# Attention phase: head normalization reworked on VectorE, with the residual add moved to GpSimd and its buffer doubled

A Trainium2 kernel in raw Bass, reviewed for correctness before it was run.

## The reference

~~~python
import numpy as np
import jax
import jax.numpy as jnp
def _softmax(x, axis=-1):
    return jax.nn.softmax(x, axis=axis)
def _gelu(x):
    return jax.nn.gelu(x, approximate=True)
def _silu(x):
    return jax.nn.silu(x)
def _sigmoid(x):
    return jax.nn.sigmoid(x)
def _layernorm(x, axis=-1, eps=1e-05):
    m = jnp.mean(x, axis=axis, keepdims=True)
    v = jnp.var(x, axis=axis, keepdims=True)
    return (x - m) / jnp.sqrt(v + eps)
def _scatter_add(tgt, idx, src, axis=0):
    return tgt.at[idx].add(src)
def _segment_sum(src, seg, n):
    return jax.ops.segment_sum(src, seg, n)
kernel_name = 'mk_adaln_d1_jaxref_r4_fb3e24'
def setup_inputs(seed: int=0):
    np.random.seed(seed)
    _w = jnp.asarray
    def _L0_attn_setup():
        import jax, jax.numpy as jnp
        import numpy as np
        HIDDEN = 512
        N_HEADS = 16
        HEAD_DIM = HIDDEN // N_HEADS
        ROTARY_DIM = 32
        ROPE_BASE = 10000.0
        NEG_INF = -10000.0
        def _rope_cos_sin(seqlen, dtype):
            inv_freq = 1.0 / ROPE_BASE ** (jnp.arange(0, ROTARY_DIM, 2, dtype=jnp.float32) / ROTARY_DIM)
            t = jnp.arange(seqlen, dtype=jnp.float32)
            freqs = jnp.outer(t, inv_freq)
            return (jnp.cos(freqs).astype(dtype), jnp.sin(freqs).astype(dtype))
        def _apply_rotary(u, cos, sin):
            u_rot, u_pass = (u[..., :ROTARY_DIM], u[..., ROTARY_DIM:])
            u1, u2 = (u_rot[..., :ROTARY_DIM // 2], u_rot[..., ROTARY_DIM // 2:])
            c = cos[None, :, None, :]
            s = sin[None, :, None, :]
            rot = jnp.concatenate([u1 * c - u2 * s, u1 * s + u2 * c], axis=-1)
            return jnp.concatenate([rot, u_pass], axis=-1)
        key = jax.random.key(seed)
        k1, k2, k3 = jax.random.split(key, 3)
        x = jax.random.normal(k1, (2, 512, HIDDEN), dtype=jnp.float32)
        Wqkv_w = jax.random.normal(k2, (3 * HIDDEN, HIDDEN), dtype=jnp.float32) * (1.0 / np.sqrt(HIDDEN))
        Wqkv_b = jax.random.normal(k3, (3 * HIDDEN,), dtype=jnp.float32) * 0.01
        return {'x': x, 'Wqkv_w': Wqkv_w, 'Wqkv_b': Wqkv_b}
    _L0_attn_in = _L0_attn_setup()
    def _L0_ffn_setup():
        import jax, jax.numpy as jnp
        import numpy as np
        HIDDEN = 512
        NUM_EXPERTS = 32
        TOP_K = 4
        MOE_INTER = 192
        GROUP = 2
        NUM_CHUNK = NUM_EXPERTS // GROUP
        CHUNK_INTER = 128
        SMALL_SCALE = 0.05
        def _routing(x2d, gate_w):
            logits = x2d @ gate_w.T
            rw = jax.nn.softmax(logits.astype(jnp.float32), axis=-1)
            scores = jax.nn.sigmoid(logits.astype(jnp.float32))
            _, sel = jax.lax.top_k(scores, TOP_K)
            w = jnp.take_along_axis(rw, sel, axis=-1)
            w = w / w.sum(axis=-1, keepdims=True)
            return (w.astype(x2d.dtype), sel)
        def _moe(x2d, Wg, Wu, Wd, cw):
            g = jnp.einsum('th,ehi->eti', x2d, Wg)
            u = jnp.einsum('th,ehi->eti', x2d, Wu)
            a = jax.nn.silu(g) * u * cw.T[:, :, None]
            return jnp.einsum('eti,eih->th', a, Wd)
        key = jax.random.key(seed)
        ks = jax.random.split(key, 8)
        s = 0.02
        B, S = (2, 512)
        return {'hidden_states': jax.random.normal(ks[0], (B, S, HIDDEN), jnp.float32), 'gate_w': jax.random.normal(ks[1], (NUM_EXPERTS, HIDDEN), jnp.float32) * s, 'Wg': jax.random.normal(ks[2], (NUM_EXPERTS, HIDDEN, MOE_INTER), jnp.float32) * s, 'Wu': jax.random.normal(ks[3], (NUM_EXPERTS, HIDDEN, MOE_INTER), jnp.float32) * s, 'Wd': jax.random.normal(ks[4], (NUM_EXPERTS, MOE_INTER, HIDDEN), jnp.float32) * s, 'cWg': jax.random.normal(ks[5], (NUM_CHUNK, HIDDEN, CHUNK_INTER), jnp.float32) * s, 'cWu': jax.random.normal(ks[6], (NUM_CHUNK, HIDDEN, CHUNK_INTER), jnp.float32) * s, 'cWd': jax.random.normal(ks[7], (NUM_CHUNK, CHUNK_INTER, HIDDEN), jnp.float32) * s}
    _L0_ffn_in = _L0_ffn_setup()
    _L0_c = _w((lambda *s: np.random.randn(*s).astype(np.float32) * 0.05)(1, 512))
    _L0_wmod = _w((lambda *s: np.random.randn(*s).astype(np.float32) * 0.05)(512, 6 * 512) * 512 ** (-0.5))
    _d = {'L0_attn_x': _L0_attn_in['x'], 'L0_attn_Wqkv_w': _L0_attn_in['Wqkv_w'], 'L0_attn_Wqkv_b': _L0_attn_in['Wqkv_b'], 'L0_ffn_gate_w': _L0_ffn_in['gate_w'], 'L0_ffn_Wg': _L0_ffn_in['Wg'], 'L0_ffn_Wu': _L0_ffn_in['Wu'], 'L0_ffn_Wd': _L0_ffn_in['Wd'], 'L0_ffn_cWg': _L0_ffn_in['cWg'], 'L0_ffn_cWu': _L0_ffn_in['cWu'], 'L0_ffn_cWd': _L0_ffn_in['cWd'], 'L0_c': _L0_c, 'L0_wmod': _L0_wmod}
    _x0 = _d['L0_attn_x']
    _d['L0_attn_x'] = jax.random.normal(jax.random.fold_in(jax.random.key(seed), 1), (1, 2048, 512), dtype=_x0.dtype)
    del _x0
    return _d
def reference(L0_attn_x, L0_attn_Wqkv_w, L0_attn_Wqkv_b, L0_ffn_gate_w, L0_ffn_Wg, L0_ffn_Wu, L0_ffn_Wd, L0_ffn_cWg, L0_ffn_cWu, L0_ffn_cWd, L0_c, L0_wmod):
    def _L0_attn_ref(x, Wqkv_w, Wqkv_b):
        import jax, jax.numpy as jnp
        import numpy as np
        HIDDEN = 512
        N_HEADS = 16
        HEAD_DIM = HIDDEN // N_HEADS
        ROTARY_DIM = 32
        ROPE_BASE = 10000.0
        NEG_INF = -10000.0
        def _rope_cos_sin(seqlen, dtype):
            inv_freq = 1.0 / ROPE_BASE ** (jnp.arange(0, ROTARY_DIM, 2, dtype=jnp.float32) / ROTARY_DIM)
            t = jnp.arange(seqlen, dtype=jnp.float32)
            freqs = jnp.outer(t, inv_freq)
            return (jnp.cos(freqs).astype(dtype), jnp.sin(freqs).astype(dtype))
        def _apply_rotary(u, cos, sin):
            u_rot, u_pass = (u[..., :ROTARY_DIM], u[..., ROTARY_DIM:])
            u1, u2 = (u_rot[..., :ROTARY_DIM // 2], u_rot[..., ROTARY_DIM // 2:])
            c = cos[None, :, None, :]
            s = sin[None, :, None, :]
            rot = jnp.concatenate([u1 * c - u2 * s, u1 * s + u2 * c], axis=-1)
            return jnp.concatenate([rot, u_pass], axis=-1)
        B, S, _ = x.shape
        qkv = jnp.einsum('bse,oe->bso', x, Wqkv_w) + Wqkv_b
        qkv = qkv.reshape(B, S, 3, N_HEADS, HEAD_DIM)
        cos, sin = _rope_cos_sin(S, x.dtype)
        q = _apply_rotary(qkv[:, :, 0], cos, sin)
        k = _apply_rotary(qkv[:, :, 1], cos, sin)
        v = qkv[:, :, 2]
        scale = 1.0 / np.sqrt(HEAD_DIM)
        scores = jnp.einsum('bthd,bshd->bhts', q, k * scale)
        causal_mask = jnp.triu(jnp.full((S, S), NEG_INF, dtype=scores.dtype), 1)
        scores = scores + causal_mask
        attn = jax.nn.softmax(scores, axis=-1)
        out = jnp.einsum('bhts,bshd->bthd', attn, v)
        return out.reshape(B, S, N_HEADS * HEAD_DIM)
    def _L0_ffn_ref(hidden_states, gate_w, Wg, Wu, Wd, cWg, cWu, cWd):
        import jax, jax.numpy as jnp
        import numpy as np
        HIDDEN = 512
        NUM_EXPERTS = 32
        TOP_K = 4
        MOE_INTER = 192
        GROUP = 2
        NUM_CHUNK = NUM_EXPERTS // GROUP
        CHUNK_INTER = 128
        SMALL_SCALE = 0.05
        def _routing(x2d, gate_w):
            logits = x2d @ gate_w.T
            rw = jax.nn.softmax(logits.astype(jnp.float32), axis=-1)
            scores = jax.nn.sigmoid(logits.astype(jnp.float32))
            _, sel = jax.lax.top_k(scores, TOP_K)
            w = jnp.take_along_axis(rw, sel, axis=-1)
            w = w / w.sum(axis=-1, keepdims=True)
            return (w.astype(x2d.dtype), sel)
        def _moe(x2d, Wg, Wu, Wd, cw):
            g = jnp.einsum('th,ehi->eti', x2d, Wg)
            u = jnp.einsum('th,ehi->eti', x2d, Wu)
            a = jax.nn.silu(g) * u * cw.T[:, :, None]
            return jnp.einsum('eti,eih->th', a, Wd)
        B, S, H = hidden_states.shape
        T = B * S
        x = hidden_states.reshape(T, H)
        w, sel = _routing(x, gate_w)
        rows = jnp.arange(T)[:, None]
        cw_large = jnp.zeros((T, NUM_EXPERTS), x.dtype).at[rows, sel].add(w)
        cw_small = jnp.zeros((T, NUM_CHUNK), x.dtype).at[rows, sel // GROUP].add(w)
        large = _moe(x, Wg, Wu, Wd, cw_large)
        small = _moe(x, cWg, cWu, cWd, cw_small)
        return (large + SMALL_SCALE * small).reshape(B, S, H)
    x = L0_attn_x
    mod = (_silu(L0_c) @ L0_wmod).reshape(L0_c.shape[0], 6, 1, -1)
    sa, ca, ga, sb, cb, gb = (mod[:, 0], mod[:, 1], mod[:, 2], mod[:, 3], mod[:, 4], mod[:, 5])
    ga = (2 * (ga >= 0) - 1) * jnp.maximum(jnp.abs(ga), 0.25)
    gb = (2 * (gb >= 0) - 1) * jnp.maximum(jnp.abs(gb), 0.25)
    h = _layernorm(x, axis=-1) * (1 + ca) + sa
    x = x + ga * _L0_attn_ref(h, L0_attn_Wqkv_w, L0_attn_Wqkv_b)
    h = _layernorm(x, axis=-1) * (1 + cb) + sb
    x = x + gb * _L0_ffn_ref(h, L0_ffn_gate_w, L0_ffn_Wg, L0_ffn_Wu, L0_ffn_Wd, L0_ffn_cWg, L0_ffn_cWu, L0_ffn_cWd)
    return x
_drawn_inputs = setup_inputs
def setup_inputs(seed=0):
    import zlib
    import numpy as np
    out = dict(_drawn_inputs(seed))
    spreads = {}
    factors = {'L0_attn_Wqkv_b': 8.0,
     'L0_ffn_gate_w': 8.0,
     'L0_ffn_Wg': 8.0,
     'L0_ffn_Wu': 8.0,
     'L0_ffn_Wd': 8.0,
     'L0_ffn_cWg': 8.0,
     'L0_ffn_cWu': 8.0,
     'L0_ffn_cWd': 8.0}
    for name, (base, spread) in spreads.items():
        noise = np.random.default_rng([zlib.crc32(name.encode()), seed]).standard_normal(out[name].shape)
        drawn = base * np.exp(spread * noise) if base else spread * noise
        out[name] = jnp.asarray(drawn.astype(out[name].dtype))
    for name, factor in factors.items():
        out[name] = (out[name] * factor).astype(out[name].dtype)
    return out
~~~

## The kernel before

This version passed the check below.

Parts that the change does not touch are left out, as marked.

~~~python
from contextlib import ExitStack
import numpy as np
import concourse.bass as bass
from concourse import mybir
F32 = mybir.dt.float32
F32R = mybir.dt.float32r
F16 = mybir.dt.float16
I32 = mybir.dt.int32
U32 = mybir.dt.uint32
ALU = mybir.AluOpType
ACT = mybir.ActivationFunctionType
AX = mybir.AxisListType
P = 128
T, D = 2048, 512
H, DH = 16, 32
KT = D // P
TT = T // P
CH = 512
NCH = T // CH
EPS = 1e-5
GROUPS_1, GROUPS_2 = (0, 1, 2), (3, 4, 5)
SWAP = [(i + DH // 2) % DH for i in range(DH)]
# ... lines 23 to 48 left out
def modulation_and_projection(nc, d, keep):
    with ExitStack() as ctx:
        sb = lambda name, shape, dt=F32: ctx.enter_context(nc.sbuf_tensor(name, shape, dt))
        sem = lambda name: ctx.enter_context(nc.semaphore(name))
        pb = lambda name: ctx.enter_context(nc.psum_tensor(name, [P, CH], F32))
# ... lines 54 to 109 left out
        JOBS = 8
        block = ctx.enter_context(nc.Block())
        @block.sync
        def _(sp):
# ... lines 114 to 116 left out
            sp.dma_start(wmod[:, 0], wm[0]).then_inc(s_wmod[0], 16)
            sp.dma_start(x_all[:, 0:4], xs[0]).then_inc(s_x0, 16)
            sp.dma_start(wmod[:, 1], wm[1]).then_inc(s_wmod[1], 16)
            sp.dma_start(b_qk[:, :], d["b_qk"]).then_inc(s_bias, 16)
# ... lines 121 to 124 left out
            for r in range(4):
                sp.dma_start(cos_t[DH * r:DH * r + DH, :], d["cos"]).then_inc(s_tab, 16)
                sp.dma_start(sin_t[DH * r:DH * r + DH, :], d["sin"]).then_inc(s_tab, 16)
            for c in range(1, NCH):
                sp.dma_start(x_all[:, 4 * c:4 * c + 4], xs[c]).then_inc(s_x, 16)
            sp.dma_start(wmod[:, 2], wm[2]).then_inc(s_wmod[2], 16)
            with sp.Fori(0, NCH) as c:
                for j in range(JOBS):
                    s, o = divmod(j, KT)
                    rows = slice(o * P, (o + 1) * P)
                    sp.wait_ge(s_hi, c * JOBS + j + 1)
                    sp.dma_start(d["qk_parts"][0, s, rows, bass.ds(c * CH, CH)], part_hi[:, j % 2].bitcast(F32)).then_inc(s_store[j % 2], 16)
                    sp.wait_ge(s_lo, c * JOBS + j + 1)
                    sp.dma_start(d["qk_parts"][1, s, rows, bass.ds(c * CH, CH)], part_lo[:, j % 2].bitcast(F32)).then_inc(s_store[j % 2], 16)
            for b in range(2):
                sp.wait_ge(s_store[b], NCH * JOBS * 16)
        @block.gpsimd
        def _(pool):
            nc.gpsimd.memset(ident[:, :], 0.0).then_inc(s_const, 1)
            pool.wait_ge(s_const, 1)
            nc.gpsimd.affine_select(out=ident[:, :], in_=ident[:, :], compare_op=ALU.not_equal, fill=1.0,
                                    base=0, pattern=[[-1, P]], channel_multiplier=1).then_inc(s_const, 1)
            nc.gpsimd.memset(v_all[:, :, :, DH:DH + 1], 1.0).then_inc(s_const, 1)
            nc.gpsimd.memset(eps_col[:, :], EPS).then_inc(s_const, 1)
            pool.wait_ge(s_silu, 1)
            nc.gpsimd.tensor_copy(silu_cb[:, :, :], silu_c[:, :].unsqueeze(2).to_broadcast([P, KT, P])).then_inc(s_sb, 1)
            pool.wait_ge(s_tab, 16 * 8)
            with pool.Fori(0, NCH) as c:
                for j in range(JOBS):
                    wait_apart(pool, s_bi, c * JOBS + j + 1, s_tab)
                    if j >= 2:
                        pool.wait_ge(s_rot, c * JOBS + j - 1)
                    nc.gpsimd.tensor_tensor(by_cos[:, j % 2], biased[:, j % 2], cos_t[:, bass.ds(c * CH, CH)],
                                            ALU.mult).then_inc(s_cos, 1)
                pool.wait_ge(s_rot, c * JOBS + JOBS)
        @block.scalar
        def _(act):
# ... lines 162 to 197 left out
        def _(dve):
            def ln(c, first):
                if not first:
                    dve.wait_ge(s_x, (NCH - 1) * 16)
                for t in range(4):
                    nc.vector.bn_stats(stats[:, t], x_all[:, bass.ds(c * 4 + t, 1)].rearrange("p o n -> p (o n)")).then_inc(s_st, 1)
                wait_apart(dve, s_st, c * 4 + 4, s_x0)
                for t in range(4):
# ... lines 206 to 214 left out
            def mod_part(i):
                dve.wait_ge(s_mod, i + 1)
                nc.vector.tensor_scalar(mod_col[:, i], pm[i][:, 0:KT], float(i), None,
                                        ALU.add).then_inc(s_modc, 1)
            def chunk(c, last):
                for j in range(JOBS):
# ... lines 221 to 226 left out
                    nc.vector.tensor_tensor(swapped[:, j % 2], swapped[:, j % 2], sin_t[:, bass.ds(c * CH, CH)],
                                            ALU.mult).then_inc(s_sw2, 1)
                    dve.wait_ge(s_sw2, n + 1)
                    dve.wait_ge(s_cos, n + 1)
# ... lines 231 to 233 left out
                    nc.vector.tensor_tensor(rotated[:, j % 2], by_cos[:, j % 2], swapped[:, j % 2],
                                            ALU.add).then_inc(s_rot, 1)
                    dve.wait_ge(s_hi, n + 1)
                    if j >= 2:
# ... lines 238 to 242 left out
                for t in range(4):
                    dve.wait_ge(s_pj, c * 12 + JOBS + t + 1)
                    nc.vector.tensor_tensor(v_all[:, bass.ds(c * 4 + t, 1), :, 0:DH].rearrange("p o h w -> p (o h) w"),
                                            pj[t % 4][:, :].rearrange("p (h w) -> p h w", w=DH),
                                            b_v[:, :].rearrange("p (h w) -> p h w", w=DH), ALU.add).then_inc(s_v, 1)
            dve.wait_ge(s_x0, 16)
            ln(0, True)
# ... lines 250 to 305 left out
PAIRS = H // 2
BLK = 2 * NCH
QK_ROWS = 3 * DH
MASK = -56576.0
def block_pairs():
    return [(h, c, kt) for h in range(2) for c in range(NCH) for kt in range(0, 4 * c + 4, 2)]
def first_query(c, kt):
    return 0 if c == 0 and kt == 1 else max(0, (kt - 4 * c) * P)
def pv_until(k):
# ... lines 315 to 317 left out
SLOTS = block_pairs()
UNITS = max_units()
LAST_OF_CHUNK = [n for n, (i, c, _) in enumerate(UNITS) if i % 4 == 3 and c == i // 4]
N_S = len(SLOTS)
N_BLK = 2 * N_S
KEEP_P = 8
PV_LAG = 2
TURN_LAG = 4
UNIT_FROM, UNIT_TO = 5, N_S - 3
# ... lines 327 to 332 left out
ITEMS = max_items()
N_I = len(ITEMS)
ROWS_ITEM = [ITEMS.index(("rows", cq)) for cq in range(NCH)]
def items_of(slot):
    last = [N_I - 1] if slot == N_S - 1 else []
    span = UNIT_TO - UNIT_FROM + 1
    return [y for y in range(N_I - 1) if UNIT_FROM + y * span // (N_I - 1) == slot] + last
def ended_chunk(slot):
    h, c, kt = SLOTS[slot]
    return NCH * h + c if kt == 4 * c + 2 else None
def attention(nc, d, keep):
    with ExitStack() as ctx:
        sb = lambda name, shape, dt=F32: ctx.enter_context(nc.sbuf_tensor(name, shape, dt))
        sem = lambda name: ctx.enter_context(nc.semaphore(name))
        pb = lambda name, shape: ctx.enter_context(nc.psum_tensor(name, shape, F32))
        ident, v_all, x_all, gate_row, mod_col, silu_c, silu_cb = (
            keep[n] for n in ("ident", "v_all", "x_all", "gate_row", "mod_col", "silu_c", "silu_cb"))
        rows = QK_ROWS + 2
        q_st = [[sb(f"q_st{b}{h}", [rows, T], F32R) for h in range(2)] for b in range(2)]
        k_st = [[sb(f"k_st{b}{h}", [rows, T], F32R) for h in range(2)] for b in range(2)]
        v_h = [sb(f"v_h{h}", [P, TT, DH + 1]) for h in range(2)]
        probs = sb("probs", [P, KEEP_P, CH])
        o_t = sb("o_t", [P, 2, CH])
        wmod = sb("wmod_late", [P, 3, KT, D])
        floor_t = sb("floor_t2", [P, 2, D])
        ident16 = sb("ident16", [P, P], F16)
        mask16 = sb("mask16", [P, P], F16)
        max_part = sb("max_part", [P, 2, TT, NCH])
        max_q = sb("max_q", [P, 2, 4])
        neg_hi = sb("neg_hi", [P, 2, 4], F32R)
        neg_cols = sb("neg_cols", [P, 2, 2, 4])
        neg_rows = sb("neg_rows", [16, 2, P], F32R)
        o_sum = sb("o_sum", [P, 4, DH + 1])
        rden = sb("rden", [P, 4])
        out_h = sb("out_h", [P, 4, DH])
        s_bank = pb("s_bank", [P, 2, CH])
        m_bank = pb("m_bank", [P, 2, 2, CH])
        o_bank = pb("o_bank", [P, 2, CH])
        s_cst = sem("constants_set2")
        s_zero = sem("o_bank_zeroed")
        s_lead = [[sem(f"stack{b}{h}_leading_loaded") for h in range(2)] for b in range(2)]
        s_ones = sem("ones_of_k_set")
        s_ld = [[sem(f"stack{b}{h}_loaded") for h in range(2)] for b in range(2)]
        s_vh = sem("v_head_copied")
        s_max = sem("max_scores_done")
        s_red = sem("max_reduced")
        s_mq = sem("max_of_chunk_done")
        s_nh = sem("neg_hi_done")
        s_nc = sem("neg_cols_done")
        s_mrow = [sem(f"neg_rows{c}_placed") for c in range(NCH)]
        s_s = sem("scores_done")
        s_exp = sem("exp_done")
        s_mask = sem("probs_masked")
        s_pv = sem("pv_done")
        s_oe = sem("o_t_copied")
        s_comb = sem("o_turned")
        s_half = sem("even_half_copied")
        s_sum = sem("halves_added")
        s_rd = sem("denominator_done")
        s_norm = sem("normalized")
        s_og = sem("output_gated")
        s_x2 = sem("x_added")
        s_wmod = sem("wmod_late_loaded")
        s_mod = sem("mod_done2")
        s_modc = sem("mod_copied2")
        s_flo = sem("gate_floor2")
        block = ctx.enter_context(nc.Block())
        MASKED = [n for n, (h, c, kt) in enumerate(SLOTS) if kt >= 4 * c]
        @block.sync
        def _(sp):
            parts = d["qk_parts"]
            def load(pair, b, h, leading=(True, False)):
                order = [(0, 0), (0, 1), (1, 0)] if h == 0 else [(0, 1), (0, 0), (1, 0)]
                src = bass.ds((pair * 2 + h) * DH, DH)
                for lead in leading:
                    for r, (qp, kp) in enumerate(order):
                        if ((qp, kp) == (0, 0)) == lead:
                            done = (s_lead if lead else s_ld)[b][h]
                            rows = slice(r * DH, (r + 1) * DH)
                            sp.dma_start(q_st[b][h][rows, :].bitcast(F32), parts[qp, 0, src, :]).then_inc(done, 16)
                            sp.dma_start(k_st[b][h][rows, :].bitcast(F32), parts[kp, 1, src, :]).then_inc(done, 16)
            def place_max(pair, b, cq):
                sp.wait_ge(s_red, pair * N_I + ROWS_ITEM[cq] + 1)
                for h in range(2):
                    for part in range(2):
                        r = h * 8 + part * 4
                        sp.dma_start(q_st[b][h][QK_ROWS + part:QK_ROWS + part + 1, cq * CH:(cq + 1) * CH].bitcast(F32),
                                     neg_rows[r:r + 4, cq % 2, :].bitcast(F32)).then_inc(s_mrow[cq], 16)
            def step(it, s, more):
# ... lines 422 to 424 left out
                if more:
                    sp.wait_ge(s_s, st * N_BLK + N_BLK // 2)
                    load(st + 2, s, 0)
                place_max(st + 1, 1 - s, 2)
                place_max(st + 1, 1 - s, 3)
                if more:
                    sp.wait_ge(s_s, st * N_BLK + N_BLK)
                    load(st + 2, s, 1)
            for leading in ((True,), (False,)):
# ... lines 434 to 439 left out
            for cq in range(NCH):
                place_max(0, 0, cq)
            with sp.Fori(0, PAIRS // 2 - 1) as it:
                for s in range(2):
                    step(it, s, True)
            step(PAIRS // 2 - 1, 0, False)
            for c in range(NCH):
                sp.wait_ge(s_mrow[c], PAIRS * 64)
        @block.gpsimd
        def _(pool):
            def copy_v(head, h):
                nc.gpsimd.tensor_copy(v_h[h][:, :, :], v_all[:, :, bass.ds(head, 1), :].rearrange("p t o w -> p t (o w)")
                                      ).then_inc(s_vh, 1)
            nc.gpsimd.memset(ident16[:, :], 0.0).then_inc(s_cst, 1)
            nc.gpsimd.memset(mask16[:, :], 0.0).then_inc(s_cst, 1)
            pool.wait_ge(s_cst, 2)
            nc.gpsimd.affine_select(out=ident16[:, :], in_=ident16[:, :], compare_op=ALU.not_equal, fill=1.0,
                                    base=0, pattern=[[-1, P]], channel_multiplier=1).then_inc(s_cst, 1)
            nc.gpsimd.affine_select(out=mask16[:, :], in_=mask16[:, :], compare_op=ALU.is_ge, fill=MASK,
                                    base=0, pattern=[[-1, P]], channel_multiplier=1).then_inc(s_cst, 1)
            pool.wait_ge(s_cst, 4)
            for b in range(2):
                for h in range(2):
                    nc.gpsimd.memset(k_st[b][h][QK_ROWS:QK_ROWS + 2, :].bitcast(F32), 1.0).then_inc(s_ones, 1)
            pool.wait_ge(s_ones, 4)
            for h in range(2):
                copy_v(h, h)
            def step(st, first, last):
                for n in MASKED:
                    h, c, kt = SLOTS[n]
                    for j in range(2):
                        blk = 2 * n + j
                        wait_apart(pool, s_exp, st * N_BLK + blk + 1, s_cst)
                        q0 = first_query(c, kt + j)
                        w = (kt + j - 4 * c) * P + P - q0
                        tile = probs[:, blk % KEEP_P, q0:q0 + w]
                        nc.gpsimd.affine_select(out=tile, in_=tile, compare_op=ALU.is_ge, fill=0.0,
                                                base=P - w, pattern=[[1, w]], channel_multiplier=-1).then_inc(s_mask, 1)
                    if c == 0 and kt == 2:
                        if h == 0 and not first:
                            wait_apart(pool, s_pv, st * N_BLK, s_cst)
                            copy_v(2 * st + 1, 1)
                        if h == 1 and not last:
                            wait_apart(pool, s_pv, st * N_BLK + N_BLK // 2, s_cst)
                            copy_v(2 * st + 2, 0)
            step(0, True, False)
            with pool.Fori(0, PAIRS // 2 - 1) as it:
                for s in range(2):
                    step(2 * it + 1 + s, False, False)
            step(PAIRS - 1, False, True)
        @block.scalar
        def _(act):
            def copy_o(st, k, first):
                act.wait_ge(s_pv, st * N_BLK + pv_until(k))
                if not (first and k < 2):
                    act.wait_ge(s_comb, 8 * st + k - 1)
                nc.scalar.activation(o_t[:, k % 2], o_bank[:, k % 2], ACT.Copy).then_inc(s_oe, 1)
            def step(st, first, last):
                for n in range(N_S):
                    h, c, kt = SLOTS[n]
                    for j in range(2):
                        blk = 2 * n + j
                        act.wait_ge(s_s, st * N_BLK + blk + 1)
                        if not (first and blk < KEEP_P):
                            act.wait_ge(s_pv, st * N_BLK + blk - KEEP_P + 1)
                        q0 = first_query(c, kt + j)
                        nc.scalar.activation(probs[:, blk % KEEP_P, q0:], s_bank[:, blk % 2, q0:], ACT.Exp,
                                             scale=DH ** -0.5).then_inc(s_exp, 1)
                    if n >= PV_LAG and ended_chunk(n - PV_LAG) is not None:
                        copy_o(st, ended_chunk(n - PV_LAG), first)
                    if n == PV_LAG - 1 and not first:
                        copy_o(st - 1, 2 * NCH - 1, False)
# ... lines 512 to 520 left out
        def _(dve):
# ... lines 522 to 524 left out
                nc.vector.tensor_reduce(max_part[:, :, i, c], m_bank[:, y % 2, :, 0:w], AX.X, ALU.max).then_inc(s_red, 1)
            def max_of_chunk(pair, cq):
                m = pair * NCH + cq
                dve.wait_ge(s_red, pair * N_I + ITEMS.index(("unit", LAST_OF_CHUNK[cq])) + 1)
                nc.vector.tensor_reduce(max_q[:, :, :], max_part[:, :, 4 * cq:4 * cq + 4, 0:cq + 1], AX.X,
                                        ALU.max).then_inc(s_mq, 1)
                dve.wait_ge(s_mq, m + 1)
                nc.vector.tensor_scalar(neg_hi[:, :, :], max_q[:, :, :], -1.0, None, ALU.mult).then_inc(s_nh, 1)
                dve.wait_ge(s_nh, m + 1)
                nc.vector.tensor_copy(neg_cols[:, :, 0], neg_hi[:, :, :]).then_inc(s_nc, 1)
                nc.vector.scalar_tensor_tensor(neg_cols[:, :, 1], max_q[:, :, :], -1.0, neg_hi[:, :, :], ALU.mult,
                                               ALU.subtract).then_inc(s_nc, 1)
            def copy_rows(pair, y, cq, first):
                dve.wait_ge(s_max, pair * N_I + y + 1)
                if cq >= 2:
                    dve.wait_ge(s_mrow[cq - 2], (pair + 1) * 64)
                elif not first:
                    dve.wait_ge(s_mrow[cq + 2], pair * 64)
                nc.vector.tensor_copy(neg_rows[:, cq % 2], m_bank[0:16, y % 2, 0, 0:P]).then_inc(s_red, 1)
            def item(pair, y, first):
                what, arg = ITEMS[y]
                if what == "rows":
                    copy_rows(pair, y, arg, first)
                else:
                    reduce_unit(pair, y, arg)
                    if arg in LAST_OF_CHUNK:
                        max_of_chunk(pair, LAST_OF_CHUNK.index(arg))
            def normalize(st, k, head):
                h, c = divmod(k, 4)
                dve.wait_ge(s_comb, 8 * st + k + 1)
                o = o_bank[:, k % 2].rearrange("p (i half w) -> p i half w", i=4, half=2)
                nc.vector.tensor_copy(o_sum[:, :, :], o[:, :, 0, 0:DH + 1]).then_inc(s_half, 1)
                dve.wait_ge(s_half, 8 * st + k + 1)
                nc.vector.tensor_tensor(o_sum[:, :, :], o_sum[:, :, :], o[:, :, 1, 0:DH + 1], ALU.add).then_inc(s_sum, 1)
                dve.wait_ge(s_sum, 8 * st + k + 1)
                nc.vector.reciprocal(rden[:, :], o_sum[:, :, DH]).then_inc(s_rd, 1)
                dve.wait_ge(s_rd, 8 * st + k + 1)
                nc.vector.tensor_tensor(out_h[:, :, :], o_sum[:, :, 0:DH], rden[:, :].unsqueeze(2).to_broadcast([P, 4, DH]),
                                        ALU.mult).then_inc(s_norm, 1)
                dve.wait_ge(s_norm, 8 * st + k + 1)
                cols = bass.ds(head * DH, DH)
                nc.vector.tensor_tensor(out_h[:, :, :], out_h[:, :, :], gate_row[:, 0:1, cols].to_broadcast([P, 4, DH]),
                                        ALU.mult).then_inc(s_og, 1)
                dve.wait_ge(s_og, 8 * st + k + 1)
                nc.vector.tensor_tensor(x_all[:, 4 * c:4 * c + 4, cols], x_all[:, 4 * c:4 * c + 4, cols], out_h[:, :, :],
                                        ALU.add).then_inc(s_x2, 1)
                dve.wait_ge(s_x2, 8 * st + k + 1)
            nc.vector.memset(o_bank[:, :, :], 0.0).then_inc(s_zero, 1)
            for y in range(N_I):
                item(0, y, True)
            for i in range(2):
                dve.wait_ge(s_mod, i + 1)
                nc.vector.tensor_scalar(mod_col[:, 2 + i], s_bank[:, i, 0:KT], float(i), None, ALU.add).then_inc(s_modc, 1)
            dve.wait_ge(s_mod, 3)
            gate_floor(nc, dve, gate_row[:, 1], o_bank[:, 1], floor_t, s_flo, 0)
            def step(st, first, last):
                for what, arg in timeline(first, last):
                    if what == "item":
                        item(st + 1, arg, False)
                    elif what == "turn":
                        normalize(st, arg, 2 * st + arg // NCH)
                    elif what == "turn before":
                        normalize(st - 1, arg, 2 * st - 2 + arg // NCH)
            step(0, True, False)
            with dve.Fori(0, PAIRS // 2 - 1) as it:
                for s in range(2):
                    step(2 * it + 1 + s, False, False)
            step(PAIRS - 1, False, True)
        @block.tensor
        def _(pe):
            def unit(pair, b, y, u):
                i, c, w = UNITS[u]
                last = None
                diagonal = c == i // 4
                for h in range(2):
                    r = slice(h * DH, (h + 1) * DH)
                    last = nc.tensor.matmul(m_bank[:, y % 2, h, 0:w], q_st[b][h][r, i * P:(i + 1) * P],
                                            k_st[b][h][r, c * CH:c * CH + w], start=True, stop=True)
                if diagonal:
                    for h in range(2):
                        last = nc.tensor.matmul(m_bank[:, y % 2, h, w - P:w], ident16[:, :], mask16[:, :],
                                                start=False, stop=True, skip_group_check=True)
                last.then_inc(s_max, 1)
            def item(pair, b, y, first):
                if not (first and y < 2):
                    pe.wait_ge(s_red, pair * N_I + y - 1)
                what, arg = ITEMS[y]
                if what == "unit":
                    unit(pair, b, y, arg)
                else:
                    pe.wait_ge(s_nc, 2 * (pair * NCH + arg) + 2)
                    nc.tensor.transpose(m_bank[0:16, y % 2, 0, 0:P], neg_cols[:, :, :, :].rearrange("p h s i -> p (h s i)"),
                                        ident[:, :]).then_inc(s_max, 1)
            def scores(st, s, n, first):
                h, c, kt = SLOTS[n]
                for j in range(2):
                    blk = 2 * n + j
                    if not (first and blk < 2):
                        pe.wait_ge(s_exp, st * N_BLK + blk - 1)
                    q0 = first_query(c, kt + j)
                    nc.tensor.matmul(s_bank[:, blk % 2, q0:], k_st[s][h][:, (kt + j) * P:(kt + j + 1) * P],
                                     q_st[s][h][:, c * CH + q0:(c + 1) * CH], start=True, stop=True).then_inc(s_s, 1)
            def pv(st, n, first):
                h, c, kt = SLOTS[n]
                k = NCH * h + c
                masked = len([m for m in MASKED if m <= n])
                if kt >= 4 * c:
                    pe.wait_ge(s_mask, st * 2 * len(MASKED) + 2 * masked)
                else:
                    pe.wait_ge(s_exp, st * N_BLK + 2 * n + 2)
                if kt == 0:
                    if c == 0:
# ... lines 637 to 641 left out
                for j in range(2):
                    q0 = first_query(c, kt + j)
                    last = nc.tensor.matmul(o_bank[64 * j:64 * j + DH + 1, k % 2, q0:], v_h[h][:, kt + j, :],
                                            probs[:, (2 * n + j) % KEEP_P, q0:], start=(kt == 0), stop=(kt == 4 * c + 2))
                    last.then_inc(s_pv, 1)
            def turn(st, k):
                pe.wait_ge(s_oe, 8 * st + k + 1)
                for i in range(4):
                    last = nc.tensor.transpose(o_bank[:, k % 2, i * P:(i + 1) * P], o_t[:, k % 2, i * P:(i + 1) * P], ident[:, :])
                last.then_inc(s_comb, 1)
            pe.wait_ge(s_cst, 4)
            for h in range(2):
                pe.wait_ge(s_lead[0][h], 32)
# ... lines 655 to 714 left out
E_N, TOP = 32, 4
SLOT_TILE = 320
SUBS = [(0, P), (P, P), (2 * P, SLOT_TILE - 2 * P)]
REGION = -(-T // SLOT_TILE) * SLOT_TILE
N_MORE = REGION // SLOT_TILE - 1
CHUNKS = E_N // 2
ALL_SLOTS = E_N * REGION
PAIRS_MAX = CHUNKS + T * TOP // SLOT_TILE
LISTED = CHUNKS + E_N
ROWS = T * TOP
I_BIG, I_SMALL = 192, 128
I_REST = I_BIG - P
GU_COLS = 2 * I_BIG
SATURATED = 16.6355
def weight_buffers(nc, ctx):
    sb = lambda name, shape: ctx.enter_context(nc.sbuf_tensor(name, shape, F32))
    sem = lambda name: ctx.enter_context(nc.semaphore(name))
# ... lines 732 to 740 left out
def load_expert(eng, d, keep, e, b):
    eng.dma_start(keep["w_gu"][b][:, :, :], d["w_gu"][bass.ds(e, 1)].rearrange("o (k p) n -> p (o k) n", p=P)
                  ).then_inc(keep["w_gu_loaded"][b], 16)
    w_d, loaded = keep["w_d"][b], keep["w_d_loaded"][b]
    eng.dma_start(w_d[:, 0, :], d["w_d"][bass.ds(e, 1), 0:P].rearrange("o p n -> p (o n)")).then_inc(loaded, 16)
    for rows in (slice(0, I_REST), slice(I_REST, 2 * I_REST)):
        eng.dma_start(w_d[rows, 1, :], d["w_d"][bass.ds(e, 1), P:I_BIG].rearrange("o p n -> p (o n)")).then_inc(loaded, 16)
def load_chunk(eng, d, keep, c):
    eng.dma_start(keep["c_gu"][:, :, :], d["w_gu_s"][bass.ds(c, 1)].rearrange("o (k p) n -> p (o k) n", p=P)
# ... lines 750 to 752 left out
def route(nc, d, keep):
    with ExitStack() as ctx:
        sb = lambda name, shape, dt=F32: ctx.enter_context(nc.sbuf_tensor(name, shape, dt))
        sem = lambda name: ctx.enter_context(nc.semaphore(name))
        pb = lambda name, shape: ctx.enter_context(nc.psum_tensor(name, shape, F32))
# ... lines 758 to 835 left out
        def _(sp):
            sp.dma_start(gate_w[:, :, :], d["gate_t"].rearrange("(k p) e -> p k e", p=P)).then_inc(s_gw, 16)
            for b in range(2):
                load_expert(sp, d, keep, b, b)
                if b == 0:
                    load_chunk(sp, d, keep, 0)
            sp.wait_ge(s_cst, 5)
            n = P * 5
            full = ALL_SLOTS // n
# ... lines 845 to 861 left out
        @block.gpsimd
        def _(pool):
            nc.gpsimd.iota(blank[:, :], [[0, 5], [1, P]], base=ROWS, channel_multiplier=0).then_inc(s_cst, 1)
            nc.gpsimd.memset(zero_rows[:, :], 0.0).then_inc(s_cst, 1)
            nc.gpsimd.memset(ones_h[:, :], 1.0).then_inc(s_cst, 1)
            nc.gpsimd.memset(eps_col[:, :], EPS).then_inc(s_cst, 1)
            nc.gpsimd.memset(ones_f[:, :], 1.0).then_inc(s_cst, 1)
            pool.wait_ge(s_cst, 5)
            nc.gpsimd.affine_select(out=before[:, :], in_=ones_h[:, :], compare_op=ALU.is_gt, fill=0.0,
                                    base=0, pattern=[[1, P]], channel_multiplier=-1).then_inc(s_cst2, 1)
            nc.gpsimd.iota(expert_no[:, :], [[1, E_N]], base=0, channel_multiplier=0,
                           allow_small_or_imprecise_dtypes=True).then_inc(s_cst2, 1)
            nc.gpsimd.iota(region_of[:, :], [[REGION, E_N]], base=0, channel_multiplier=0,
                           allow_small_or_imprecise_dtypes=True).then_inc(s_cst2, 1)
            nc.gpsimd.iota(row_no[:, :, :], [[1, TOP], [TOP * P, TT]], base=0, channel_multiplier=TOP).then_inc(s_cst2, 1)
            nc.gpsimd.iota(start_v[:, :, :], [[SLOT_TILE, N_MORE], [2 * REGION, CHUNKS]], base=SLOT_TILE,
                           channel_multiplier=0, allow_small_or_imprecise_dtypes=True).then_inc(s_cst2, 1)
            nc.gpsimd.iota(number_1[:, :], [[0, 1]], base=1, channel_multiplier=1,
                           allow_small_or_imprecise_dtypes=True).then_inc(s_cst2, 1)
            nc.gpsimd.iota(first_i[:, 0:1], [[0, 1]], base=0, channel_multiplier=1).then_inc(s_cst2, 1)
            nc.gpsimd.iota(first_i[:, 1:2], [[0, 1]], base=0, channel_multiplier=2 * REGION).then_inc(s_cst2, 1)
            pool.wait_ge(s_blank, 16)
            for c in range(NCH):
                b = c % 2
                pool.wait_ge(s_slot, c + 1)
                for t in range(4):
                    for k in range(TOP):
                        nc.gpsimd.indirect_dma_start(
                            out=d["slots"], out_offset=bass.IndirectOffsetOnAxis(ap=slot_i[:, c, k, t:t + 1], axis=0),
                            in_=row_no[:, k, 4 * c + t:4 * c + t + 1], in_offset=None).then_inc(s_scat, 16)
            pool.wait_ge(s_scat, 16 * TOP * TT)
        @block.scalar
        def _(act):
            def modulate(c, b):
                act.wait_ge(s_mv, c + 1)
                nc.scalar.activation(std[:, :], meanvar[:, :, 1], ACT.Sqrt, bias=eps_col[:, :]).then_inc(s_std, 1)
                for k in range(KT):
                    act.wait_ge(s_tp, c * KT + k + 1)
                    nc.scalar.activation(h_t[:, b, k], tp[k % 2][:, :], ACT.Identity, bias=mod_col[:, 2, k:k + 1],
                                         scale=mod_col[:, 3, k:k + 1]).then_inc(s_ht, 1)
            act.wait_ge(s_cst, 5)
            modulate(0, 0)
            for c in range(NCH):
# ... lines 905 to 909 left out
        def _(dve):
            spread_e = lambda ap: ap.unsqueeze(1).to_broadcast([P, 4, E_N])
            def normalize(c, b):
                for t in range(4):
                    nc.vector.bn_stats(stats[:, t], x_all[:, c * 4 + t]
# ... lines 915 to 922 left out
                for t in range(4):
                    nc.vector.tensor_scalar(x_n[:, b, t], x_all[:, c * 4 + t],
                                            meanvar[:, t, 0:1], rstd[:, t:t + 1],
                                            ALU.subtract, ALU.mult).then_inc(s_xn, 1)
            def choose(c, b):
                steps = [0]
# ... lines 929 to 948 left out
                with nc.allow_low_precision("ones and zeros"):
                    nc.vector.tensor_reduce(mask_h[:, :, :], onehot[:, :, :, :].rearrange("p k t e -> p t e k"),
                                            AX.X, ALU.add).then_inc(s_mask, 1)
                link(nc.vector.tensor_reduce(row_max[:, :], logits[:, :, :], AX.X, ALU.max), False)
                link(nc.vector.tensor_tensor(picked[:, :, :, :], onehot[:, :, :, :], spread_k(logits[:, :, :]), ALU.mult))
# ... lines 954 to 963 left out
                with nc.allow_low_precision("whole numbers up to the number of tiles"):
                    link(nc.vector.tensor_reduce(count_c[:, :], mask_h[:, :, :].rearrange("p t e -> p e t"), AX.X, ALU.add))
                nc.vector.tensor_tensor(count_h[:, :], count_h[:, :], count_c[:, :], ALU.add).then_inc(s_d, 1)
                dve.wait_ge(s_d, 2 * c + 2)
                dve.wait_ge(s_e, c + 1)
# ... lines 969 to 973 left out
            LINKS = 22
# ... lines 975 to 1003 left out
            nc.vector.tensor_scalar(n_pairs[:, 0:1], flag_sum[:, N_MORE * CHUNKS - 1:], float(CHUNKS), None,
                                    ALU.add).then_inc(s_list, 1)
            dve.wait_ge(s_list, 2)
        @block.tensor
        def _(pe):
# ... lines 1009 to 1026 left out
            for c in range(NCH):
                b = c % 2
                pe.wait_ge(s_mask, c + 1)
                nc.tensor.matmul(pos[:, b], before[:, :], mask_h[:, :, :], start=True, stop=False)
                for t in range(3):
# ... lines 1032 to 1041 left out
SMALL_SCALE = 0.05
JOBS_GU = [("big", 0, P), ("big", P, P), ("big", 2 * P, P), ("small", 0, P), ("small", P, P)]
def experts(nc, d, keep):
    with ExitStack() as ctx:
        sb = lambda name, shape, dt=F32: ctx.enter_context(nc.sbuf_tensor(name, shape, dt))
        sem = lambda name: ctx.enter_context(nc.semaphore(name))
        pb = lambda name, shape: ctx.enter_context(nc.psum_tensor(name, shape, F32))
# ... lines 1049 to 1135 left out
        @block.gpsimd
        def _(pool):
            def gather(g, b):
                wait_apart(pool, s_tok, g + 1, one)
                for j, (s0, n) in enumerate(SUBS):
                    nc.gpsimd.indirect_dma_start(
                        out=x_g[b][0:n, j, :], out_offset=None, in_=d["x_norm"],
                        in_offset=bass.IndirectOffsetOnAxis(ap=toks_i[b][0:n, j:j + 1], axis=0)).then_inc(s_xg[b], 16)
            pool.sem_inc(one, 1)
            n = bound(pool)
            gather(0, 0)
            with pool.Fori(0, n) as it:
                for b in range(2):
                    g = it * 2 + b
                    gather(g + 1, 1 - b)
                    for j, (s0, m) in enumerate(SUBS):
                        wait_apart(pool, s_yc, g * 3 + j + 1, one)
                        nc.gpsimd.indirect_dma_start(
                            out=d["y_rows"], out_offset=bass.IndirectOffsetOnAxis(ap=rows_i[b][0:m, j:j + 1], axis=0),
# ... lines 1155 to 1279 left out
        def _(pe):
# ... lines 1281 to 1290 left out
            THREE = ((0, 0), (0, 1), (1, 0))
# ... lines 1292 to 1331 left out
def combine(nc, d, keep):
    with ExitStack() as ctx:
        sb = lambda name, shape, dt=F32: ctx.enter_context(nc.sbuf_tensor(name, shape, dt))
        sem = lambda name: ctx.enter_context(nc.semaphore(name))
        x_all, gate_row, weights = (keep[n] for n in ("x_all", "gate_row", "weights"))
        BUFS = 4
# ... lines 1338 to 1392 left out
def adaln_moe_kernel(nc, d):
    scratch = lambda name, shape, dt=F32: nc.dram_tensor(name, shape, dt, kind="Internal").ap()
# ... lines 1395 to 1400 left out
    with ExitStack() as ctx:
        sb = lambda name, shape, dt=F32: ctx.enter_context(nc.sbuf_tensor(name, shape, dt))
# ... lines 1403 to 1413 left out
        with ExitStack() as early:
            v_all = early.enter_context(nc.sbuf_tensor("v_all", [P, TT, H, DH + 1], F32))
# ... lines 1416 to 1427 left out
def kernel(**inputs):
# ... lines 1429 to 1451 left out
    d = {n: nc.dram_tensor(f"in_{n}", v.shape, mybir.dt.from_np(v.dtype), kind="ExternalInput").ap() for n, v in arrays.items()}
    d["out"] = nc.dram_tensor("out", (T, D), F32, kind="ExternalOutput").ap()
# ... lines 1454 to 1457 left out
~~~

## The change

The change takes work off VectorE in the attention phase. Division by the softmax denominator and multiplication by the gate become one fused `scalar_tensor_tensor` per query tile. GpSimd now adds the gated head output to `x_all`, between its causal-mask selects, at the slots where the PE turns a finished chunk. `out_h` gets two halves so that VectorE can prepare the next chunk while GpSimd still adds the previous one, with `s_norm` and `s_x2` as the hand-over in each direction.

~~~diff
--- before.py
+++ after.py
@@ -363,9 +363,9 @@
         neg_cols = sb("neg_cols", [P, 2, 2, 4])
         neg_rows = sb("neg_rows", [16, 2, P], F32R)
         o_sum = sb("o_sum", [P, 4, DH + 1])
         rden = sb("rden", [P, 4])
-        out_h = sb("out_h", [P, 4, DH])
+        out_h = sb("out_h", [P, 2, 4, DH])
         s_bank = pb("s_bank", [P, 2, CH])
         m_bank = pb("m_bank", [P, 2, 2, CH])
         o_bank = pb("o_bank", [P, 2, CH])
         s_cst = sem("constants_set2")
@@ -389,9 +389,8 @@
         s_half = sem("even_half_copied")
         s_sum = sem("halves_added")
         s_rd = sem("denominator_done")
         s_norm = sem("normalized")
-        s_og = sem("output_gated")
         s_x2 = sem("x_added")
         s_wmod = sem("wmod_late_loaded")
         s_mod = sem("mod_done2")
         s_modc = sem("mod_copied2")
@@ -463,26 +462,43 @@
                     nc.gpsimd.memset(k_st[b][h][QK_ROWS:QK_ROWS + 2, :].bitcast(F32), 1.0).then_inc(s_ones, 1)
             pool.wait_ge(s_ones, 4)
             for h in range(2):
                 copy_v(h, h)
+            def residual(st, k):
+                h, c = divmod(k, NCH)
+                wait_apart(pool, s_norm, 8 * st + k + 1, s_cst)
+                at = x_all[:, 4 * c:4 * c + 4, bass.ds((2 * st + h) * DH, DH)]
+                nc.gpsimd.tensor_tensor(at, at, out_h[:, k % 2], ALU.add).then_inc(s_x2, 1)
+                wait_apart(pool, s_x2, 8 * st + k + 1, s_cst)
+            def mask(st, n):
+                h, c, kt = SLOTS[n]
+                for j in range(2):
+                    blk = 2 * n + j
+                    wait_apart(pool, s_exp, st * N_BLK + blk + 1, s_cst)
+                    q0 = first_query(c, kt + j)
+                    w = (kt + j - 4 * c) * P + P - q0
+                    tile = probs[:, blk % KEEP_P, q0:q0 + w]
+                    nc.gpsimd.affine_select(out=tile, in_=tile, compare_op=ALU.is_ge, fill=0.0,
+                                            base=P - w, pattern=[[1, w]], channel_multiplier=-1).then_inc(s_mask, 1)
             def step(st, first, last):
-                for n in MASKED:
+                for n in range(N_S):
                     h, c, kt = SLOTS[n]
-                    for j in range(2):
-                        blk = 2 * n + j
-                        wait_apart(pool, s_exp, st * N_BLK + blk + 1, s_cst)
-                        q0 = first_query(c, kt + j)
-                        w = (kt + j - 4 * c) * P + P - q0
-                        tile = probs[:, blk % KEEP_P, q0:q0 + w]
-                        nc.gpsimd.affine_select(out=tile, in_=tile, compare_op=ALU.is_ge, fill=0.0,
-                                                base=P - w, pattern=[[1, w]], channel_multiplier=-1).then_inc(s_mask, 1)
-                    if c == 0 and kt == 2:
-                        if h == 0 and not first:
-                            wait_apart(pool, s_pv, st * N_BLK, s_cst)
-                            copy_v(2 * st + 1, 1)
-                        if h == 1 and not last:
-                            wait_apart(pool, s_pv, st * N_BLK + N_BLK // 2, s_cst)
-                            copy_v(2 * st + 2, 0)
+                    if n in MASKED:
+                        mask(st, n)
+                        if c == 0 and kt == 2:
+                            if h == 0 and not first:
+                                wait_apart(pool, s_pv, st * N_BLK, s_cst)
+                                copy_v(2 * st + 1, 1)
+                            if h == 1 and not last:
+                                wait_apart(pool, s_pv, st * N_BLK + N_BLK // 2, s_cst)
+                                copy_v(2 * st + 2, 0)
+                    if n < TURN_LAG:
+                        if not first and n == TURN_LAG - 1:
+                            residual(st - 1, 2 * NCH - 1)
+                    elif ended_chunk(n - TURN_LAG) is not None:
+                        residual(st, ended_chunk(n - TURN_LAG))
+                if last:
+                    residual(st, 2 * NCH - 1)
             step(0, True, False)
             with pool.Fori(0, PAIRS // 2 - 1) as it:
                 for s in range(2):
                     step(2 * it + 1 + s, False, False)
@@ -548,28 +564,24 @@
                 else:
                     reduce_unit(pair, y, arg)
                     if arg in LAST_OF_CHUNK:
                         max_of_chunk(pair, LAST_OF_CHUNK.index(arg))
-            def normalize(st, k, head):
-                h, c = divmod(k, 4)
+            def normalize(st, k, head, first):
                 dve.wait_ge(s_comb, 8 * st + k + 1)
                 o = o_bank[:, k % 2].rearrange("p (i half w) -> p i half w", i=4, half=2)
                 nc.vector.tensor_copy(o_sum[:, :, :], o[:, :, 0, 0:DH + 1]).then_inc(s_half, 1)
                 dve.wait_ge(s_half, 8 * st + k + 1)
                 nc.vector.tensor_tensor(o_sum[:, :, :], o_sum[:, :, :], o[:, :, 1, 0:DH + 1], ALU.add).then_inc(s_sum, 1)
                 dve.wait_ge(s_sum, 8 * st + k + 1)
                 nc.vector.reciprocal(rden[:, :], o_sum[:, :, DH]).then_inc(s_rd, 1)
                 dve.wait_ge(s_rd, 8 * st + k + 1)
-                nc.vector.tensor_tensor(out_h[:, :, :], o_sum[:, :, 0:DH], rden[:, :].unsqueeze(2).to_broadcast([P, 4, DH]),
-                                        ALU.mult).then_inc(s_norm, 1)
-                dve.wait_ge(s_norm, 8 * st + k + 1)
+                if not (first and k < 2):
+                    dve.wait_ge(s_x2, 8 * st + k - 1)
                 cols = bass.ds(head * DH, DH)
-                nc.vector.tensor_tensor(out_h[:, :, :], out_h[:, :, :], gate_row[:, 0:1, cols].to_broadcast([P, 4, DH]),
-                                        ALU.mult).then_inc(s_og, 1)
-                dve.wait_ge(s_og, 8 * st + k + 1)
-                nc.vector.tensor_tensor(x_all[:, 4 * c:4 * c + 4, cols], x_all[:, 4 * c:4 * c + 4, cols], out_h[:, :, :],
-                                        ALU.add).then_inc(s_x2, 1)
-                dve.wait_ge(s_x2, 8 * st + k + 1)
+                for i in range(4):
+                    last = nc.vector.scalar_tensor_tensor(out_h[:, k % 2, i], o_sum[:, i, 0:DH], rden[:, i:i + 1],
+                                                          gate_row[:, 0, cols], ALU.mult, ALU.mult)
+                last.then_inc(s_norm, 1)
             nc.vector.memset(o_bank[:, :, :], 0.0).then_inc(s_zero, 1)
             for y in range(N_I):
                 item(0, y, True)
             for i in range(2):
@@ -581,11 +593,11 @@
                 for what, arg in timeline(first, last):
                     if what == "item":
                         item(st + 1, arg, False)
                     elif what == "turn":
-                        normalize(st, arg, 2 * st + arg // NCH)
+                        normalize(st, arg, 2 * st + arg // NCH, first)
                     elif what == "turn before":
-                        normalize(st - 1, arg, 2 * st - 2 + arg // NCH)
+                        normalize(st - 1, arg, 2 * st - 2 + arg // NCH, False)
             step(0, True, False)
             with dve.Fori(0, PAIRS // 2 - 1) as it:
                 for s in range(2):
                     step(2 * it + 1 + s, False, False)
~~~

## The check

The check is the build for the chip, then a run in the instruction-level simulator with its race detector on. The run must end, and the outputs must be finite and agree with the reference within bounds. The ways it can end:

A. it passes
B. a data race: two accesses to the same memory (SBUF, PSUM or DRAM) that nothing orders, a PSUM bank conflict among them
C. a semaphore race: a wait that different increments can meet, or an increment or clear that is not ordered with a wait and can change what the wait sees
D. deadlock or hang: instructions wait on each other for ever, whether the build finds the cycle, the simulator stops, or the run times out
E. NaN or inf turns up in an output or on the way
F. wrong values: finite, but they differ from the reference by more than the check allows
G. a read of memory that was never written or still holds another tile's data, or an access out of bounds
H. the build refuses the kernel: no space, an operand or instruction that the hardware rules do not allow, or a check of the builder such as low-precision accumulation
I. the chip stops the program with an error

## The review, before the run

**`out_h`, VectorE to GpSimd.** Four `scalar_tensor_tensor` instructions write `out_h[:, k % 2, i]`, and only the last carries `last.then_inc(s_norm, 1)`. VectorE is a strict FIFO, so that increment follows the other three writes. The PE code already uses the same form in `turn` and `unit`. GpSimd reads after `wait_apart(pool, s_norm, 8 * st + k + 1, s_cst)`. There is one increment per chunk and eight per step, so the value is exact.

**`out_h`, reuse.** Before writing half `k % 2`, VectorE needs residual `8*st+k-2` finished, which is a count of `8*st+k-1`. That is `dve.wait_ge(s_x2, 8 * st + k - 1)`. At st=1, k=0 it asks for 7, so residual 6 of step 0 is done. Only chunks 0 and 1 of step 0 skip it. The "turn before" call passes `False` with k=7, which is correct.

**Count and order of residuals.** Chunks end at slots 1, 5, 11, 19, 21, 25, 31, 39. Residuals 0 to 6 fall at slots 5, 9, 15, 23, 25, 29, 35. Residual 7 falls at slot 3 of the next step, or after the loop when `last`. That gives 64 in total, in the order of the normalizations. The head `2*st+h` matches `2 * st + arg // NCH`.

**Deadlock.** Residual k at slot n holds back the masks after n. The PE's turn k needs chunk k's PV, whose masks end at slot n-4. With `PV_LAG` 2, PE work near slot n needs masks only to about n-2, and GpSimd issues `mask(st, n)` before that residual. VectorE waits only for residual k-2, which GpSimd reaches without normalization k. The `copy_v` waits keep their place after the masks of slots 1 and 21. No cycle closes.

**Mask counts.** `n in MASKED` visits the same slots in the same order, so the `s_mask` totals awaited in `pv` still hold.

**`x_all`.** Only GpSimd touches it in this phase now, on a distinct chunk and head each time. Its trailing wait on `s_x2` leaves the last add complete before the block ends.

**`o_sum` and `rden`.** The read-after-write steps keep their waits on `s_half`, `s_sum` and `s_rd`. The old code also waited on `s_norm` and later semaphores on VectorE, and that is gone.

The next `tensor_copy(o_sum...)` can therefore follow the previous chunk's fused reads with only a `s_comb` wait between. For chunks 0 and 1, mask 5 is issued before residual 0, so `s_comb` does not carry `s_norm` transitively. Chunks 3 to 4, 4 to 5 and 7 to the next 0 are alike.

This is a write after a read on one in-order engine: the earlier instruction streams its inputs before the later one writes. The hazard the Trainium skill measures in "VectorE: DVE Perf Modes" is the opposite one, read after write. The reuse of `rden` also has the next `s_sum` wait in front of it. The unfenced reuse of `o_sum` deserves the least trust, since a detector demanding a semaphore even here would report it.

**Shapes and operands.** `out_h[:, k % 2, i]`, `o_sum[:, i, 0:DH]` and `gate_row[:, 0, cols]` are all [128, 32], and `rden[:, i:i+1]` is a per-partition scalar. The GpSimd add is [128, 4, 32] on both inputs, all in SBUF. GpSimd does not touch PSUM.

**Space.** `out_h` grows from 512 to 1024 bytes per partition. The attention buffers and visible kept tensors come to about 191 KiB against roughly 208 usable.

**Numerics.** `(o * rden) * gate` and the fp32 add keep the old order. No slice is read before it is written.

Chances: A 76, B 14, C 2, D 3, E 0.5, F 1.5, G 1, H 1.5, I 0.5.

Forecast: A

## The result

The version failed with a data race.

~~~text
RaceCondition: Single-core race (core 0)
WRITE(o_sum) without proper synchronization with prior op READ(o_sum) which is DVE instruction #386, but this WRITE is only synchronized with DVE instructions through #385.
Prior Instruction I-4741 : DVE TensorScalarPtr out=[dt.float32@out_h_set+128:[[256, 128], [1, 32]]] in=[dt.float32@o_sum_set:[[132, 128], [1, 32]], dt.float32@rden_set:[[4, 128], [1, 1]], dt.float32@gate_row_set:R[DVE_tmp_4752][[1024, 128], [1, 32]]] op0=AluOpType.mult reverse0=False op1=AluOpType.mult reverse1=False apply_transpose=False is_tensor_scalar_addr=False is_scalar_tensor_tensor=True is_tensor_tensor_scan=False negate_second_output=False 
Current Instruction I-4774 : DVE TensorCopy wait:S[o_turned]>=R[DVE_tmp_4771] out=[dt.float32@o_sum_set:[[132, 128], [1, 132]]] in=[dt.float32@o_bank_set:[[1024, 128], [128, 4], [1, 33]]]  update:S[even_half_copied]++1
~~~

## The repair

A later version passed the same check. Against the failing version:

~~~diff
--- before.py
+++ after.py
@@ -560,18 +560,20 @@
             def item(pair, y, first):
                 what, arg = ITEMS[y]
                 if what == "rows":
                     copy_rows(pair, y, arg, first)
                 else:
                     reduce_unit(pair, y, arg)
                     if arg in LAST_OF_CHUNK:
                         max_of_chunk(pair, LAST_OF_CHUNK.index(arg))
             def normalize(st, k, head, first):
+                if not (first and k == 0):
+                    dve.wait_ge(s_norm, 8 * st + k)
                 dve.wait_ge(s_comb, 8 * st + k + 1)
                 o = o_bank[:, k % 2].rearrange("p (i half w) -> p i half w", i=4, half=2)
                 nc.vector.tensor_copy(o_sum[:, :, :], o[:, :, 0, 0:DH + 1]).then_inc(s_half, 1)
                 dve.wait_ge(s_half, 8 * st + k + 1)
                 nc.vector.tensor_tensor(o_sum[:, :, :], o_sum[:, :, :], o[:, :, 1, 0:DH + 1], ALU.add).then_inc(s_sum, 1)
                 dve.wait_ge(s_sum, 8 * st + k + 1)
                 nc.vector.reciprocal(rden[:, :], o_sum[:, :, DH]).then_inc(s_rd, 1)
                 dve.wait_ge(s_rd, 8 * st + k + 1)
                 if not (first and k < 2):
~~~

## Why

The fault is a missing order between one chunk's reads of `o_sum` and the next chunk's write of it. Both are VectorE instructions in `normalize`.

The earlier version multiplied `o_sum` by the reciprocal into `out_h` and then executed `dve.wait_ge(s_norm, 8 * st + k + 1)`. That wait served the next multiply, which read `out_h`. It also proved that the read of `o_sum` had finished before `normalize` could be entered again. The waits on `s_og` and `s_x2` on VectorE came later still.

The change makes these four `scalar_tensor_tensor` instructions the last readers of `o_sum`, and VectorE no longer waits for `s_norm`. The next call begins with `dve.wait_ge(s_comb, 8 * st + k + 1)` and then `nc.vector.tensor_copy(o_sum[:, :, :], ...)`. The `s_comb` increment comes from the PE's turn, so it orders the copy after the earlier reads only if the PE's history happens to include their completion.

The message agrees part by part:

- The prior instruction reads `o_sum_set` and `rden_set` without an offset, so it is the `i = 0` instruction of the four.
- Its output is at `out_h_set+128`. With `i = 0`, and 4 × 32 = 128 elements in one half of `out_h`, this is half 1, so k is odd.
- The gate column and the wait value of the copy are registers. Step 0 and the last step use Python integers, so these are loop-body instructions.
- The reciprocal stands just before the four in the code, and `s_rd` is awaited after it. That fits "only synchronized with DVE instructions through #385" against a read at #386. The other three reads follow and have no wait either.

The likeliest pair is chunk 7 of one step and chunk 0 of the next. GpSimd places residual 7 at slot 3 and residual 0 at slot 5, and `items_of` puts items at slots 5 to `N_S - 3` and the last one at slot `N_S - 1`, so none at slots 0 to 4.

Between other chunks of a loop step, VectorE items raise `s_red`, and the PE waits for `s_red` before later items. A later `s_comb` could then carry the order indirectly. For 7 to 0 neither that path nor a mask after residual 7 lies in front of the turn: chunk 0's masks are at slots 0 and 1. `timeline`, `max_units` and the PE's step are left out, so this is an inference. The message itself proves only an odd k inside the loop.

The repair adds:

`if not (first and k == 0):`
`dve.wait_ge(s_norm, 8 * st + k)`

Each chunk raises `s_norm` once, on the last of its four instructions, so `8 * st + k` means that every earlier chunk has finished its fused multiplies. For k = 0 in step st it asks for `8 * st`, which includes chunk 7 of the step before. The "turn before" call gives 8(st−1)+7, the count after its chunk 6. Only the very first chunk has no predecessor.

The wait precedes the copy, so it really orders the write after the reads and does not hide the access from the checker. The producing instructions are ahead of the wait in the same queue, so it cannot block for ever.

Nothing else in the change caused the failure. The doubled `out_h`, the removal of `s_og`, the GpSimd `residual` and `mask` functions, the `s_x2` wait and the fused operation all remain in the version that passed. The existing `s_x2` wait could not help, because it stands after the copy and reaches back only to the residual of chunk k − 2.

The evidence does not settle whether the failing version would also have given correct values, or which other pairs the checker would have reported.

## On a chip

Harm on a chip is not shown. The Trainium skill's page "VectorE: DVE Perf Modes" measures stale data for a same-engine read after a write without a semaphore, and it says that the per-instruction drain is not a data-visibility fence. It gives no measurement of a write after a read between two instructions, and in-order issue makes it plausible, though not proven, that the old reads finish first.

## The review in hindsight

The review found the exact place. It named the reuse of `o_sum`, listed "7 to the next 0", called it the spot deserving least trust, and foresaw "a detector demanding a semaphore even here". It chose A all the same.

The step that went wrong is "This is a write after a read on one in-order engine: the earlier instruction streams its inputs before the later one writes." That answers what the engine probably does. The check asks whether a wait orders the two accesses, and the review assumed an exemption for same-engine pairs that nothing supported. Between two instructions, the skill page it cited measures read after write only, and its silence about the other direction does not make that direction safe.

The diff gave the warning. The removed `dve.wait_ge(s_norm, 8 * st + k + 1)` was the first of three VectorE waits, with those on `s_og` and `s_x2`, that stood after the last read of `o_sum` and did not depend on what stood between chunks; all three were deleted. The review noted that it "is gone" and went on to conclude that, for several pairs of chunks, `s_comb` did not replace it. With a race detector in the check, that unclosed suspicion pointed to B.

Its list of uncovered pairs followed only the GpSimd path. It did not consider order carried through `s_red` and the PE, which may cover some of them.

## What to carry to other kernels

When a change deletes a same-engine wait, list every buffer the awaited instruction read as well as the one it wrote: the wait may also protect the next trip's overwrite of an input. This simulator's race detector reported a write after a read on VectorE where no wait covered the read, so in-order issue there is no argument for passing. A wait on another engine's semaphore helps only if that engine's path provably includes the completion of the read; check this at step boundaries, where intermediate work can be absent.
